# A change to a kernel

A Trainium2 kernel in raw Bass. Each change is traced through the code before it is run; then its result is given, and at the end why.

## The inputs

From the reference program:

~~~python
kernel_name = 'mk_perceiver_d2_seqx_r2_dd84e4'
~~~

The reference program's inputs, by name, type and shape:

~~~text
x: float32 [1, 512, 512]
ctx_1024: float32 [1, 8192, 512]
pos_BxS2: int32 [1, 8192]
mask_Bx1xSxS2_ik1: int32 [1, 1, 512, 8192]
L0_xattn_Wv: float32 [32, 32]
L0_xattn_Wk: float32 [32, 32]
L0_xattn_Wq: float32 [32, 32]
L0_xattn_Wo: float32 [512, 512]
L0_xattn_bo: float32 [512]
L0_attn_in_proj_w: float32 [512, 2048]
L0_attn_conv_w: float32 [1024, 4]
L0_attn_conv_b: float32 [1024]
L0_attn_x_proj_w: float32 [1024, 64]
L0_attn_dt_proj_w: float32 [32, 1024]
L0_attn_dt_proj_b: float32 [1024]
L0_attn_A_log: float32 [1024, 16]
L0_attn_D: float32 [1024]
L0_attn_out_proj_w: float32 [1024, 512]
L0_attn_ln_g: float32 [512]
L0_attn_ln_b: float32 [512]
L0_ffn_gate_w: float32 [8, 512]
L0_ffn_gate_bias: float32 [8]
L0_ffn_Wu: float32 [8, 2048, 512]
L0_ffn_bu: float32 [8, 2048]
L0_ffn_Wd: float32 [8, 512, 2048]
L0_ffn_bd: float32 [8, 512]
L0_ffn_sWu: float32 [2048, 512]
L0_ffn_sbu: float32 [2048]
L0_ffn_sWd: float32 [512, 2048]
L0_ffn_sbd: float32 [512]
L1_xattn_Wq: float32 [512, 512]
L1_xattn_Wk: float32 [512, 512]
L1_xattn_Wv: float32 [512, 512]
L1_xattn_Wo: float32 [512, 512]
L1_xattn_bo: float32 [512]
L1_attn_slope_rate: float32 [8, 1, 1]
L1_attn_qkvu_w: float32 [2048, 512]
L1_attn_qkvu_b: float32 [2048]
L1_attn_out_w: float32 [512, 512]
L1_attn_out_b: float32 [512]
L1_attn_theta: float32 [8, 1, 64]
L1_ffn_w_qkv: float32 [512, 1536]
L1_ffn_w_o: float32 [512, 512]
L1_ffn_g1: float32 [512]
L1_ffn_b1: float32 [512]
L1_ffn_wg: float32 [512, 8]
L1_ffn_w1: float32 [8, 512, 2048]
L1_ffn_bb1: float32 [8, 2048]
L1_ffn_w2: float32 [8, 2048, 512]
L1_ffn_bb2: float32 [8, 512]
L1_ffn_g2: float32 [512]
L1_ffn_b2: float32 [512]
~~~

## The kernel

This version passes the check below. Parts that the changes do not touch are left out, as marked.

~~~python
from contextlib import ExitStack
import concourse.bass as bass
from concourse import mybir
F32 = mybir.dt.float32
F32R = mybir.dt.float32r
BF16 = mybir.dt.bfloat16
F8 = mybir.dt.float8e4
I32 = mybir.dt.int32
ALU = mybir.AluOpType
ACT = mybir.ActivationFunctionType
AXIS_X = mybir.AxisListType.X
P = 128
T = 512
D = 512
S2 = 8192
TT = T // P
DT = D // P
H = 16
DH = D // H
# ... lines 20 to 29 left out
NCH = H * NKC
DIN = 1024
NST = 16
# ... lines 33 to 38 stand in the diff
NU = FF // (FU * P)
class Kernel:
    def __init__(self, nc, ins, out, ctx):
        self.nc = nc
        self.i = ins
        self.out = out
        self.ctx = ctx
        self.live, self.old, self.cleared = [], [], []
        self.ntmp = 0
        self.ident = self.sbuf(ctx, "ident", [P, P], F32)
        self.ident_big = self.sbuf(ctx, "ident_big", [P, P], BF16)
# ... lines 50 to 55 stand in the diff
    def sbuf(self, ctx, name, shape, dt):
        self.ntmp += 1
        return ctx.enter_context(self.nc.sbuf_tensor(f"{name}_{self.ntmp}", shape, dt))
    def sem(self, name, keep=False):
        self.ntmp += 1
        s = self.nc.alloc_semaphore(name=f"{name}_{self.ntmp}")
        if not keep:
            self.live.append(s)
        return s
# ... lines 65 to 75 left out
    ins = None
    for n, (lhsT, rhs) in enumerate(terms):
        ins = e.matmul(out, lhsT, rhs, start=start and n == 0, stop=stop and n == len(terms) - 1)
# ... lines 79 to 81 left out
class Constants:
    def __init__(self, k):
        self.k = k
        self.s_x, self.s_zero, self.s_ident = k.sem("s_x_loaded"), k.sem("s_ident_cleared"), k.sem("s_ident")
# ... lines 86 to 88 left out
    def pool(self, e):
        k = self.k
        e.memset(k.ident[:], 0.0).then_inc(self.s_zero, 1)
# ... lines 92 to 94 left out
        e.affine_select(out=k.ident[:], in_=k.ident[:], compare_op=ALU.not_equal, fill=1.0, base=0,
# ... lines 96 to 98 left out
class Norm:
    def __init__(self, k, ctx):
        self.k = k
        self.stats = k.sbuf(ctx, "ln_stats", [P, TT, 6], F32)
        self.mv = k.sbuf(ctx, "ln_mean_var", [P, TT, 2], F32)
        self.rstd = k.sbuf(ctx, "ln_rstd", [P, TT], F32)
        self.s_stats = k.sem("s_ln_stats")
        self.s_var = k.sem("s_ln_var")
        self.s_root = k.sem("s_ln_root")
        self.s_scaled = k.sem("s_ln_scaled")
        self.s_rec = k.sem("s_ln_rec")
        self.s_rows = k.sem("s_ln_rows")
        self.s_turned = k.sem("s_ln_turned")
        self.s_xT = k.sem("s_ln_xT")
    def dve_variance(self, v, src):
        for i in range(TT):
            v.bn_stats(self.stats[:, i, :], src[:, i, :]).then_inc(self.s_stats, 1)
        for i in range(TT):
# ... lines 117 to 122 stand in the diff
        a.activation(self.rstd[:], self.rstd[:], ACT.Sqrt).then_inc(self.s_root, 1)
    def dve_rows(self, v, dst, src):
        v.wait_ge(self.s_root, 1)
        v.reciprocal(self.rstd[:], self.rstd[:]).then_inc(self.s_rec, 1)
        v.wait_ge(self.s_rec, 1)
        for i in range(TT):
            v.tensor_scalar(dst[:, i, :], src[:, i, :], self.mv[:, i, 0:1], self.rstd[:, i:i + 1], ALU.subtract,
                            ALU.mult).then_inc(self.s_rows, 1)
    def dve_rows_gained(self, v, dst, src, gain, plus):
        for i in range(TT):
            v.scalar_tensor_tensor(out=src[:, i, :], in0=src[:, i, :], scalar=self.mv[:, i, 0:1], in1=gain,
                                   op0=ALU.subtract, op1=ALU.mult).then_inc(self.s_scaled, 1)
        v.wait_ge(self.s_root, 1)
        v.reciprocal(self.rstd[:], self.rstd[:]).then_inc(self.s_rec, 1)
        v.wait_ge(self.s_rec, 1)
        for i in range(TT):
            v.wait_ge(self.s_scaled, i + 1)
            v.scalar_tensor_tensor(out=dst[:, i, :], in0=src[:, i, :], scalar=self.rstd[:, i:i + 1], in1=plus(i),
                                   op0=ALU.mult, op1=ALU.add).then_inc(self.s_rows, 1)
    def pe_turn(self, p, src):
        p.wait_ge(self.s_rows, TT)
        for c in range(DT):
            if c >= 2:
                p.wait_ge(self.s_xT, c - 1)
            for i in range(TT):
                ins = p.transpose(self.k.bank(c % 2)[:, i * P:(i + 1) * P], src[:, i, c * P:(c + 1) * P],
                                  self.k.ident[:])
            ins.then_inc(self.s_turned, 1)
    def dve_turned(self, v, dst, gain=None):
        for c in range(DT):
            v.wait_ge(self.s_turned, c + 1)
            if gain is None:
                v.tensor_copy(dst[:, c, :], self.k.bank(c % 2)).then_inc(self.s_xT, 1)
            else:
                v.tensor_scalar(dst[:, c, :], self.k.bank(c % 2), gain[:, 0, c:c + 1], gain[:, 1, c:c + 1],
                                ALU.mult, ALU.add).then_inc(self.s_xT, 1)
# ... lines 159 to 161 left out
def prepare_context(k, mask_k, spare, m4, comb, wq0, wk0, xn, x_rows):
# ... lines 163 to 166 left out
    with ExitStack() as ctx:
# ... lines 168 to 174 left out
        norm = Norm(k, ctx)
# ... lines 176 to 183 left out
        s_whi, s_wlo = k.sem("s_w_hi"), k.sem("s_w_lo")
# ... lines 185 to 201 left out
        with nc.Block() as block:
# ... lines 203 to 255 left out
            def _(e):
                for s in range(STEPS):
# ... lines 258 to 272 left out
                    if s == 0:
                        e.wait_ge(s_wlo, 1)
# ... lines 275 to 282 left out
                    if s == 2:
# ... lines 284 to 292 left out
                        e.wait_ge(norm.s_xT, DT)
# ... lines 294 to 299 left out
            def _(e):
                for c in range(DT):
                    e.wait_ge(s_wk[c], 16)
                    e.activation(wk[0][:, c, :], w_in[0][:, c, :].bitcast(F32), ACT.Copy).then_inc(s_wkhi, 1)
                e.wait_ge(s_wv, 16)
                e.activation(wv[0][:], w_in[1][:].bitcast(F32), ACT.Copy).then_inc(s_whi, 1)
                for s in range(STEPS):
                    b = s % 2
                    for m in range(DT):
                        e.wait_ge(s_kmm, DT * s + m + 1)
                        if s == 1 and m == 0:
                            e.wait_ge(s_wlo, 1)
# ... lines 312 to 314 left out
                        e.activation(kst[b][0][:, m, :], k.bank(m), ACT.Copy).then_inc(s_khi, 1)
                    for t in range(VT):
                        e.wait_ge(s_vmm, VT * s + t + 1)
                        e.activation(vst[b][:, :, t, :], k.bank(4 + t).rearrange("p (h d) -> p h d", h=H), ACT.Copy
                                     ).then_inc(s_vcp, 1)
                    if s == 1:
                        norm.act_root(e)
            @block.vector
            def _(e):
                def split(s):
# ... lines 325 to 331 left out
                    e.tensor_tensor(cx[b][1][:], raw[b][:], cx[b][0][:].bitcast(F32), ALU.subtract).then_inc(s_cxlo, 1)
                for c in range(DT):
# ... lines 334 to 336 left out
                    e.tensor_tensor(wk[1][:, c, :], w_in[0][:, c, :].bitcast(F32), wk[0][:, c, :].bitcast(F32), ALU.subtract
                                    ).then_inc(s_wklo, 1)
                    e.wait_ge(s_cx0hi, c + 1)
                    e.tensor_tensor(cx[0][1][:, c, :], raw[0][:, c, :], cx[0][0][:, c, :].bitcast(F32), ALU.subtract
                                    ).then_inc(s_cx0lo, 1)
                e.wait_ge(s_whi, 1)
                e.tensor_tensor(wv[1][:], w_in[1][:].bitcast(F32), wv[0][:].bitcast(F32), ALU.subtract).then_inc(s_wlo, 1)
                for s in range(STEPS):
# ... lines 345 to 350 left out
                    for m in range(DT):
                        e.wait_ge(s_khi, DT * s + m + 1)
                        e.tensor_tensor(kst[b][1][:, m, :], k.bank(m), kst[b][0][:, m, :].bitcast(F32), ALU.subtract
                                        ).then_inc(s_klo, 1)
                    if s == 1:
                        e.wait_ge(base.s_x, 16)
                        norm.dve_variance(e, k.x)
                        norm.dve_rows(e, xn, k.x)
                    if s == 2:
                        e.wait_ge(s_m4, 1)
                        e.wait_ge(s_clear, 1)
                        for g in range(4):
                            rows = slice(DH * g, DH * (g + 1))
                            e.tensor_copy(m4[rows, rows], k.bank(7)[rows, rows]).then_inc(s_m4c, 1)
                        norm.dve_turned(e, k.xnT)
        k.block_over()
PAIRS = KT // 2
WAVES = KT // 4
# ... lines 369 to 374 stand in the diff
    return 2 * w + 2
def waves_done(g):
    h, p = divmod(g, PAIRS)
# ... lines 378 to 383 left out
class Banks:
    def __init__(self, banks, first, sums):
        self.bank, self.user_before = {}, {}
        self.free_at, self.used = dict.fromkeys(banks, 0), {n: -3 + j for j, n in enumerate(banks)}
        self.user = dict.fromkeys(banks)
        self._take(("rows", 0), 0, 0, first)
        for b in range(H * KT):
            h, t = divmod(b, KT)
            waves = sums.pe_waves(h)
            if t == 2 * OUT_STEP + 2 and h > 0:
                self._take(("out", h - 1), b, KT * h + OUT_BACK)
            if waves and t == 2 * wave_step(waves[0]) + 2:
                self._take(("sums", h), b, KT * h + 2 * wave_step(waves[-1]) + 6 if h + 1 < H else KT * H + 1)
            if t == 2 * ROWS_STEP + 2 and h + 1 < H:
                self._take(("rows", h + 1), b, KT * h + ROWS_BACK)
            self._take(("block", b), b, 0)
        self._take(("out", H - 1), H * KT, 0)
# ... lines 401 to 403 left out
        self.bank[user], self.user_before[user] = n, self.user[n]
        self.user[n], self.free_at[n], self.used[n] = user, back, b
class Sums:
    def __init__(self, by_dve, waves, by_dma, last_waves, last_by_dma):
        self.by_dve, self.waves, self.last_waves = by_dve, waves, last_waves
        self.dma_tiles, self.last_dma_tiles = by_dma, last_by_dma
        self.dve_adds = max(0, len(by_dve) - 1)
        self.first_two = 0 if by_dve else 1
        self.pool_adds = len(self.by_pool(0)) - self.first_two
# ... lines 413 to 420 left out
    def dma_done(self, h, p, n_dma):
        return len(self.dma_tiles) * (h // n_dma) + self.by_dma(h).index(p) + 1
    def dve_done(self, h, p):
# ... lines 424 to 429 stand in the diff
        self.row = k.sbuf(ctx, "out_bias", [P, D], F32)
        self.s_row, self.s_sum, self.s_kept = k.sem("s_out_bias"), k.sem("s_x_biased"), k.sem("s_x_kept")
    def sp_load(self, e):
        e.dma_start(self.row[:], self.bias.partition_broadcast(P)).then_inc(self.s_row, 16)
    def pool(self, e, norm):
        e.wait_ge(self.s_row, 16)
        e.wait_ge(norm.s_rows, TT)
# ... lines 437 to 443 left out
class MixedQueries:
    banks, needed, parts = (2, 3, 4, 5), {0: 2, 1: 4}, range(0, 4)
    def __init__(self, k, prob, mix):
        self.k, self.mix = k, mix
        self.dram = [k.dram(f"q_{n}_{k.ntmp}", [D, T]) for n in ("hi", "lo")]
        at = self.parts.start
        self.part = [prob[:, at + 2 * n:at + 2 * n + 2, :, :].rearrange("p n a t -> p (n a) t").bitcast(F32R) for n in range(2)]
        self.s_mm, self.s_hi, self.s_lo = k.sem("s_q_mm"), k.sem("s_q_hi"), k.sem("s_q_lo")
        self.s_out = k.sem("s_q_stored")
# ... lines 453 to 458 left out
    def sp_head(self, e, h, q_stack, s_q):
        if h == 0:
            e.wait_ge(self.s_lo, 1)
        rows = slice(h * DH, (h + 1) * DH)
# ... lines 463 to 468 left out
    def pe_chunk(self, e, c):
        e.matmul(self.k.bank(self.banks[c]), self.mix, self.k.xnT[:, c, :], start=True, stop=True).then_inc(self.s_mm, 1)
# ... lines 471 to 475 left out
    def act(self, e):
        for c in range(DT):
            e.wait_ge(self.s_mm, c + 1)
            e.activation(self.part[0][:, c, :], self.k.bank(self.banks[c]), ACT.Copy).then_inc(self.s_hi, 1)
    def dve_chunk(self, e, c):
        e.wait_ge(self.s_hi, c + 1)
        e.tensor_tensor(self.part[1][:, c, :], self.k.bank(self.banks[c]), self.part[0][:, c, :].bitcast(F32), ALU.subtract
# ... lines 483 to 490 left out
class ProjectedQueries(MixedQueries):
    banks, needed, parts = (6, 7, 0, 1), {}, range(10, 14)
    first_k = 8
    def __init__(self, k, ctx, prob, comb, x_rows):
        super().__init__(k, prob, None)
        self.comb = comb
        self.wq3 = prob[:, 0:6, :, :].rearrange("p n a t -> p (n a t)").rearrange("p (c h n) -> p c h n", c=DT, n=QROWS)
        self.wq = prob[:, 6:8, :, :].rearrange("p n a t -> p (n a) t")
        self.xn = prob[:, 8:10, :, :].rearrange("p n a t -> p (n a) t")
        self.norm = Norm(k, ctx)
        self.kept = KeptRows(k, ctx, k.i["L1_xattn_bo"], x_rows)
        self.s_wq3, self.s_wq, self.s_comb = k.sem("s_wq3"), k.sem("s_wq"), k.sem("s_comb")
# ... lines 503 to 512 left out
        ins = e.matmul(self.k.bank(self.banks[c]), self.wq[:, d, c * P:(c + 1) * P], self.k.xnT[:, d, :], start=d == 0,
                       stop=d == DT - 1)
        if d == DT - 1:
            ins.then_inc(self.s_mm, 1)
    def pe_first(self, e):
        self.norm.pe_turn(e, self.xn)
        e.wait_ge(self.s_wq, DT)
        e.wait_ge(self.norm.s_xT, DT)
# ... lines 521 to 526 left out
    def act(self, e):
        self.norm.act_root(e)
        e.wait_ge(self.s_wq3, 16)
        for c in range(DT):
            e.activation(self.wq[:, c, :].rearrange("p (h n) -> p h n", n=DH), self.wq3[:, c, :, 0:DH], ACT.Copy
                         ).then_inc(self.s_wq, 1)
        super().act(e)
    def dve_first(self, e):
        for g in range(4):
            rows = slice(g * DH, (g + 1) * DH)
            e.tensor_copy(self.comb[rows, :], self.k.ident[rows, rows]).then_inc(self.s_comb, 1)
        self.norm.dve_variance(e, self.k.x)
        self.norm.dve_rows(e, self.xn, self.k.x)
        self.norm.dve_turned(e, self.k.xnT)
# ... lines 541 to 548 left out
def cross_attention(k, ctx, lead, prob_all, den4, k_hi_lo, v_heads, wo, w_out, x_rows, comb, scale, masks, attT):
    nc = k.nc
    masked = masks is not None
    rows_m = slice(QROWS, QROWS + 2)
# ... lines 553 to 558 left out
    banks = Banks((0, 1, 7), 7, sums)
# ... lines 560 to 562 left out
    prob = [prob_all[:, n, :, :] for n in range(n_p - 2)] + [k.xnT[:, 0:2, :], k.xnT[:, 2:4, :]]
# ... lines 564 to 581 left out
    s_ddve, s_dpool, s_dsum = k.sem("s_den_dve"), k.sem("s_den_pool"), k.sem("s_den_sum")
    s_ddma = [k.sem("s_den_dma", keep=True) for _ in range(n_dma)]
    s_merge = k.sem("s_den_merged", keep=True)
# ... lines 585 to 591 stand in the diff
        return slice(c * KC, (c + 1) * KC)
    def bank_of(kind, n):
        return k.bank(banks.bank[kind, n])
    def pe_sums(h):
        return h + 1 if sums.waves else int(h + 1 == H)
    def wait_for_bank(e, kind, n):
        if banks.user_before[kind, n] is None:
            return
        kind, n = banks.user_before[kind, n]
        if kind == "block":
            e.wait_ge(s_exp, n + 1)
        elif kind == "out":
            e.wait_ge(s_dsum, n + 1)
        elif kind == "sums":
# ... lines 606 to 612 left out
    with nc.Block() as block:
        @block.sync
        def _(e):
            def load_q(h):
                rows = slice(h * DH, (h + 1) * DH)
# ... lines 618 to 621 left out
            def load_k(n):
                h, c = divmod(n, NKC)
                rows = slice(h * DH, (h + 1) * DH)
                if n >= kring:
                    e.wait_ge(s_score, 4 * (n - kring) + 4)
                elif masked and n == SLOTS_OVER_V1:
# ... lines 628 to 638 left out
            first = lead.first_k
            for n in range(first, min(kring, first + 8)):
                load_k(n)
            lead.sp_store(e)
            for n in range(first + 8, kring):
# ... lines 644 to 664 left out
        def _(e):
# ... lines 666 to 729 left out
            def sum_wave(h, w):
                first, last = sums.pe_waves(h)[0], sums.pe_waves(h)[-1]
# ... lines 732 to 800 left out
        def _(e):
            def m_hi_rows(h):
                e.wait_ge(s_topT, h + 1)
                e.activation(q_stack[h % n_q][rows_m, :], bank_of("rows", h)[rows_m, :], ACT.Copy).then_inc(s_mhi, 1)
# ... lines 805 to 827 left out
            def mask_first(b):
                wait_for_bank(e, "block", b)
                e.activation(bank_of("block", b), masks[1][:, b % KT, :], ACT.Copy, scale=BIG).then_inc(s_pre, 1)
            def take_values(h):
# ... lines 832 to 834 left out
                e.activation(o_sb[:], vbank, ACT.Copy).then_inc(s_osb, 1)
            def take_sums(h):
# ... lines 837 to 839 left out
                e.activation(den_pe, bank_of("sums", h), ACT.Copy, scale=1.0 / DH).then_inc(s_pesum, 1)
            def head_rows(h):
# ... lines 842 to 844 left out
                e.activation(attT[g, h // 4, :], out[0:DH, :], ACT.Copy).then_inc(s_att, 1)
                if h % 4 == 0 and h > 0:
                    e.wait_ge(s_div, h // 4)
                e.activation(den4[g, :], out[DH:2 * DH, :], ACT.Copy).then_inc(s_att, 1)
            lead.act(e)
            e.activation(den4[0:1, 0:1], k.ones[0:1, 0:1], ACT.Exp).then_inc(s_warm, 1)
            if masked:
                for q in range(PAIRS):
# ... lines 853 to 855 left out
                    e.activation(masks[0][:, i, 2 * c2 * KC:2 * (c2 + 1) * KC],
                                 k.psum[:, a:a + 2, :].rearrange("p b n -> p (b n)"), ACT.Copy).then_inc(s_maskq, 1)
# ... lines 858 to 876 left out
        def _(e):
# ... lines 878 to 914 left out
            def den_sum(h):
                g = slice(DH * (h % 4), DH * (h % 4) + DH)
# ... lines 917 to 922 left out
            def reciprocal(g, cols):
                e.wait_ge(s_dsum, 4 * (g + 1))
                e.reciprocal(den4[:, cols], den4[:, cols]).then_inc(s_rec, 1)
# ... lines 926 to 936 left out
            for g in range(H * PAIRS):
# ... lines 938 to 949 left out
                if h % 4 == 0 and h > 0 and p in REC_STEPS:
                    n = REC_STEPS.index(p)
                    reciprocal(h // 4 - 1, slice(n * T // RECS, (n + 1) * T // RECS))
            den_sum(H - 1)
            for i in range(TT):
                cols = slice(i * P, (i + 1) * P)
                reciprocal(H // 4 - 1, cols)
                e.wait_ge(s_rec, RECS * (H // 4 - 1) + i + 1)
                e.tensor_tensor(attT[:, DT - 1, cols], attT[:, DT - 1, cols], den4[:, cols], ALU.mult).then_inc(s_div, 1)
            e.wait_ge(s_xback, 16)
# ... lines 960 to 965 stand in the diff
            e.wait_ge(s_sign, 1)
            e.memset(lo_sign[QROWS:QROWS + 1, :], 0.0).then_inc(s_sign, 1)
            for n in range(kring):
# ... lines 969 to 1001 left out
            def divide(g):
                e.wait_ge(s_rec, RECS * (g + 1))
                e.tensor_tensor(attT[:, g, :], attT[:, g, :], den4[:], ALU.mult).then_inc(s_div, 1)
            for h in range(H):
                for p in range(PAIRS):
# ... lines 1007 to 1014 left out
                    elif p in sums.by_pool(h)[sums.first_two:]:
# ... lines 1016 to 1049 left out
def scan_inputs(k, u, zs, w_steps):
    nc = k.nc
    PAD = 3
    with ExitStack() as ctx:
        w = k.sbuf(ctx, "in_proj", [P, DT, 2 * DIN], F32)
        w_part = [k.sbuf(ctx, "in_proj_" + n, [P, DT, 2 * DIN], F32R) for n in ("hi", "lo")]
        x_part = [k.sbuf(ctx, "x_" + n, [P, DT, T], F32R) for n in ("hi", "lo")]
        xn = k.sbuf(ctx, "xn", [P, TT, D], F32)
        xm = k.sbuf(ctx, "xm", [P, TT, D], F32)
        col = k.sbuf(ctx, "ln_gb", [P, 2, DT], F32)
# ... lines 1060 to 1081 stand in the diff
                                 (w_steps.dtw, k.i["L0_attn_dt_proj_w"]), (w_steps.dtb, k.i["L0_attn_dt_proj_bC"]),
                                 (w_steps.dcol, k.i["L0_attn_DC"]),
                                 (w_steps.a, k.i["L0_attn_A_log"].rearrange("(k p) n -> p k n", p=P))):
                    e.dma_start(dst[:], src).then_inc(s_steps, 16)
                k.clear_old(e)
# ... lines 1087 to 1117 stand in the diff
                    e.wait_ge(s_taken, m + 1)
                    e.tensor_scalar(u[:, m, :], up[b][:, 0:T], cw[:, m, 0:1], None, ALU.mult).then_inc(s_conv, 1)
                    for j in range(1, 4):
                        e.wait_ge(s_conv, 4 * m + j)
                        e.scalar_tensor_tensor(out=u[:, m, :], in0=up[b][:, j:j + T], scalar=cw[:, m, j:j + 1],
# ... lines 1123 to 1129 stand in the diff
                        nu, nz = users(n - 3)
                        e.wait_ge(s_taken, nu)
                        e.wait_ge(s_silu, nz)
# ... lines 1133 to 1142 stand in the diff
                                      start=c == 0, stop=c == DT - 1)
                    ins.then_inc(s_proj, 1)
                e.wait_ge(s_steps, 80)
                for m in range(GT):
                    e.wait_ge(s_u, m + 1)
                    e.matmul(k.bank(7)[0:DTR + 2 * NST, :], w_steps.xp[:, m, :], u[:, m, :], start=m == 0,
# ... lines 1149 to 1162 stand in the diff
                    if n % 2:
                        e.activation(zs[:, m, :], k.bank(2 + n % 4), ACT.Silu).then_inc(s_silu, 1)
                        continue
                    if m >= 3:
                        e.wait_ge(s_conv, 4 * (m - 2))
                    e.activation(up[m % 3][:, PAD:], k.bank(2 + n % 4), ACT.Copy).then_inc(s_taken, 1)
                    e.wait_ge(s_conv, 4 * (m + 1))
                    e.activation(u[:, m, :], u[:, m, :], ACT.Silu, bias=cb[:, m:m + 1]).then_inc(s_u, 1)
# ... lines 1171 to 1173 left out
class StepWeights:
    def __init__(self, k, ctx):
        self.xp = k.sbuf(ctx, "x_proj", [P, GT, DTR + 2 * NST], F32)
        self.dtw = k.sbuf(ctx, "dt_proj", [DTR, DIN], F32)
        self.dtb = k.sbuf(ctx, "dt_bias", [P, GT], F32)
        self.dcol = k.sbuf(ctx, "D_col", [P, GT], F32)
        self.a = k.sbuf(ctx, "A", [P, GT, NST], F32)
POOL_C = (2, 6, 10, 14)
def scan_states(k, u, zs, w, s_half):
# ... lines 1183 to 1192 left out
    with ExitStack() as tmp:
# ... lines 1194 to 1199 left out
        s_a, s_diag, s_dbc, s_rows = k.sem("s_A"), k.sem("s_D_diag"), k.sem("s_dbc"), k.sem("s_b_c_rows")
        s_b, s_c = [[k.sem(f"s_{n}_spread") for _ in range(per)] for n in "bc"]
# ... lines 1202 to 1219 left out
        with nc.Block() as block:
            @block.sync
            def _(e):
                e.wait_ge(s_dbc, 1)
                e.dma_start(bc_rows.rearrange("(n t) -> n t", t=T), dbc[DTR:, :]).then_inc(s_rows, 16)
                e.wait_ge(s_rows, 16)
# ... lines 1226 to 1230 left out
                e.dma_start(k.xnT[:], out_w[:, 0:DT, :]).then_inc(s_half, 16)
                k.clear_old(e)
            @block.scalar
            def _(e):
                for m in range(GT):
                    e.wait_ge(s_dtmm, m + 1)
                    e.activation(du[:, m, :], k.bank(m % n_dt), ACT.Abs, bias=w.dtb[:, m:m + 1]).then_inc(s_abs, 1)
                e.wait_ge(s_abs, GT)
                e.activation(du[:], du[:], ACT.Exp, scale=-1.0).then_inc(s_expabs, 1)
                e.wait_ge(s_expabs, 1)
                e.activation(du[:, 0, :], du[:, 0, :], ACT.Ln, bias=1.0).then_inc(s_ln, 1)
                e.activation(du[:, 1:, :], du[:, 1:, :], ACT.Ln, bias=1.0).then_inc(s_ln, 1)
                e.wait_ge(s_a, 1)
                e.wait_ge(s_relu, GT)
                for n in range(last):
# ... lines 1246 to 1252 left out
                    e.activation(da(n), delta[:, m, :], ACT.Exp, scale=a[:, m, st:st + 1]).then_inc(s_da, 1)
            @block.gpsimd
            def _(e):
# ... lines 1256 to 1276 left out
                def c_states(n):
                    if n < NST:
                        e.wait_ge(s_c[n // NH], 16)
                    e.wait_ge(s_h, n + 1)
                    e.tensor_tensor(db_of(n), db_of(n), spread[1][:, n % NST, :], ALU.mult).then_inc(s_cp, 1)
                for m in range(GT):
                    e.tensor_scalar(d_diag[:, m, :], k.ident[:], w.dcol[:, m:m + 1], None, ALU.mult).then_inc(s_diag, 1)
# ... lines 1284 to 1292 left out
            def _(e):
# ... lines 1294 to 1296 left out
                def c_states(n):
                    if n < NST:
                        e.wait_ge(s_c[n // NH], 16)
# ... lines 1300 to 1346 left out
def l0_scan(k):
# ... lines 1348 to 1350 left out
    with ExitStack() as outer:
# ... lines 1352 to 1357 left out
        with ExitStack() as ctx:
            w = k.sbuf(ctx, "out_proj", [P, GT - DT, D], F32)
            s_w, s_mm, s_x = k.sem("s_out_w"), k.sem("s_out_mm"), k.sem("s_x_added")
# ... lines 1361 to 1397 left out
class Routes:
    def __init__(self, k, ctx):
        self.w01 = [k.sbuf(ctx, f"weight_{n}", [P, TT], F32) for n in range(2)]
        self.slot = [k.sbuf(ctx, f"slot_{n}", [P, TT], F32) for n in range(2)]
        self.slot_i = [k.sbuf(ctx, f"slot_int_{n}", [P, TT], I32) for n in range(2)]
        self.expert_i = k.sbuf(ctx, "spill_expert_int", [P, SPILL], I32)
class Router:
    def __init__(self, k, tmp, routes, w_gate, bias_row, softmax):
        self.k, self.to, self.w_gate, self.bias_row, self.softmax = k, routes, w_gate, bias_row, softmax
        self.s = k.sbuf(tmp, "scores", [P, TT, E], F32)
        self.before = k.sbuf(tmp, "before", [P, E, E], F32)
# ... lines 1409 to 1420 left out
        self.first = k.sbuf(tmp, "spill_first", [P, E], F32)
# ... lines 1422 to 1430 left out
        self.s_sel, self.s_count, self.s_done = k.sem("s_route_sel"), k.sem("s_route_count"), k.sem("s_route_done")
# ... lines 1432 to 1455 left out
        both = self.sel[2]
# ... lines 1457 to 1585 left out
class BiasRows:
    def __init__(self, k, tmp, cols, down_b):
        self.k, self.cols, self.down_b = k, cols, down_b
        self.up = k.dram(f"up_bias_{k.ntmp}", [2, E, FF])
        self.down = k.dram(f"down_bias_{k.ntmp}", [2, E, D])
        self.part = [k.sbuf(tmp, f"up_bias_{n}", [P, P], F32R) for n in ("hi", "lo")]
        self.down_part = [k.sbuf(tmp, f"down_bias_{n}", [E, D], F32R) for n in ("hi", "lo")]
        self.s_mm, self.s_hi, self.s_lo = k.sem("s_bias_mm"), k.sem("s_bias_hi"), k.sem("s_bias_lo")
        self.s_out = k.sem("s_bias_stored")
# ... lines 1595 to 1614 left out
class Rows:
    def __init__(self, k, src, part):
        self.src, self.part = src, part
        self.s_hi, self.s_lo = k.sem("s_rows_hi"), k.sem("s_rows_lo")
# ... lines 1619 to 1626 left out
class ExpertWeights:
    def __init__(self, k, ctx, loaded, split, raw=()):
        self.loaded, self.split = loaded, split
        self.raw = [*raw] + [k.sbuf(ctx, "weight_raw", [P, FU, D], F32) for _ in range(RAW - len(raw))]
        self.hi = [k.sbuf(ctx, "weight_hi", [P, FU, D], F32R) for _ in range(RING)]
        self.lo = [k.sbuf(ctx, "weight_lo", [P, FU, D], F32R) for _ in range(RING)]
        self.s_raw = [k.sem("s_raw", keep=True) for _ in range(RAW)]
        self.s_whi, self.s_wlo = k.sem("s_w_hi", keep=True), k.sem("s_w_lo", keep=True)
# ... lines 1635 to 1643 left out
class ExpertBiases:
    def __init__(self, k, ctx):
        self.up_b = [k.sbuf(ctx, "up_b_rows", [P, D], F32R) for _ in range(2)]
        self.down_b = [k.sbuf(ctx, "down_b_rows", [P, D], F32R) for _ in range(2)]
        self.ones2 = k.sbuf(ctx, "ones_2", [P, P], F32R)
        self.s_zero, self.s_one = k.sem("s_bias_zero"), k.sem("s_bias_ones")
        self.s_upb = [k.sem("s_up_b", keep=True) for _ in range(2)]
        self.s_downb = [k.sem("s_down_b", keep=True) for _ in range(2)]
# ... lines 1652 to 1668 left out
class SlotRows:
    def __init__(self, k, ctx, rows, route, early, first, spare):
        self.k, self.rows, self.route, self.early, self.spare = k, rows, route, early, spare
        self.pick = k.sbuf(ctx, "pick", [P, TT, GRP * P], F32R)
        self.slot_no = spare[:, 0, :]
        self.slot_in = k.sbuf(ctx, "slot_in_group", [P, NGRP, 2, TT], F32)
        self.xg = [first]
        self.s_no = k.sem("s_slot_no")
        self.s_in, self.s_pick1, self.s_pick = [k.sem(n, keep=True) for n in ("s_slot_in", "s_pick_first", "s_pick")]
        self.s_gat, self.s_xhi, self.s_xlo = [k.sem(n, keep=True) for n in ("s_slot_x_mm", "s_slot_x_hi", "s_slot_x_lo")]
    def bank(self, g, n):
        if g > 0:
            return self.k.bank(6 + n % 2)
        return self.k.bank((6, 7, 4, 5, 6, 7, 4, 5)[n] if self.early else (6 + n) % 8)
# ... lines 1683 to 1717 left out
def sparse_experts(k, ctx, slots, route, bias, biases, weights, up_w, down_w, func, acc, spare):
# ... lines 1719 to 1726 left out
    hi, lo, s_wlo = weights.hi, weights.lo, weights.s_wlo
    up_b, down_b, ones2, s_upb, s_downb = biases.up_b, biases.down_b, biases.ones2, biases.s_upb, biases.s_downb
    slot_no, xg, s_xhi, s_xlo = slots.slot_no, slots.xg, slots.s_xhi, slots.s_xlo
# ... lines 1730 to 1743 left out
    with nc.Block() as block:
        @block.sync
        def _(e):
# ... lines 1747 to 1762 left out
            for q, (kind, s) in enumerate(ORDER):
                b, u = divmod(s, NU)
                src = (up_w, down_w)[kind]
# ... lines 1766 to 1852 left out
        def _(e):
            def weight_hi(kind, s):
                q = PLACE[kind, s]
                if q >= RING:
                    e.wait_ge(s_used, q - RING + 1)
                if q >= weights.split:
                    weights.act(e, q)
# ... lines 1860 to 1950 left out
class SharedExpert:
    def __init__(self, k, ctx, up_w, down_w, up_b, down_b, acc, func, scale, tiles, x_part):
        self.k, self.up_w, self.down_w, self.up_b, self.down_b = k, up_w, down_w, up_b, down_b
        self.acc, self.func, self.scale = acc, func, scale
        self.last = NU * FU
        self.x_part = x_part
        self.raw = [tiles.raw[2 * b:2 * b + 2] for b in range(2)]
        self.part = [[[tiles.hi[2 * b + n], tiles.lo[2 * b + n]] for n in range(2)] for b in range(2)]
        self.hidden = [k.xnT[:, n, :] for n in range(3)]
        self.h_part = [[k.sbuf(ctx, f"hidden_{h}", [P, T], F32R)[:] for h in ("hi", "lo")] for _ in range(3)]
        self.s_raw = [[k.sem("s_up_raw"), k.sem("s_down_raw")] for _ in range(2)]
        self.s_whi, self.s_wlo = k.sem("s_w_hi"), k.sem("s_w_lo")
        self.s_xhi, self.s_xlo = k.sem("s_x_hi"), k.sem("s_x_lo")
        self.s_up, self.s_hid, self.s_hhi, self.s_hlo = k.sem("s_up"), k.sem("s_hidden"), k.sem("s_h_hi"), k.sem("s_h_lo")
        self.s_down, self.s_acc = k.sem("s_down"), k.sem("s_acc")
        self.s_part, self.s_bias = k.sem("s_scaled_bias"), k.sem("s_acc_biased")
# ... lines 1967 to 2061 left out
def l0_experts(k):
    with ExitStack() as outer:
        xn = k.sbuf(outer, "xn", [P, TT, D], F32)
        x_part = [k.sbuf(outer, f"x_rows_{n}", [P, TT, D], F32R) for n in ("hi", "lo")]
# ... lines 2066 to 2069 left out
        first = [k.sbuf(outer, f"x_then_slot_x_{n}", [P, DT, T], F32R)[:] for n in ("hi", "lo")]
        slots = SlotRows(k, outer, rows, to, True, first, xn)
        with ExitStack() as ctx:
# ... lines 2073 to 2080 left out
            bias = BiasRows(k, ctx, cols, down_b[:])
            ex = SharedExpert(k, ctx, k.i["L0_ffn_sWu"], k.i["L0_ffn_sWd"], up_b, shared_b[:], k.x, ACT.Gelu, 0.1,
                              weights, first)
            s_w = k.sem("s_moe0")
# ... lines 2085 to 2183 left out
def l1_linear(k):
    nc, i = k.nc, k.i
    with ExitStack() as ctx:
# ... lines 2187 to 2209 left out
        xn = k.sbuf(ctx, "xn_then_gated", [P, TT, D], F32)
        gated, sq = xn, turns
        later = ["u0", "q2", "k2", "q3", "k3", "u1", "u2", "u3"]
        norm = Norm(k, ctx)
        s_c, s_pairs = k.sem("s_linc"), k.sem("s_pairs")
        s_w = {n: k.sem("s_linw_" + n) for n in w}
# ... lines 2216 to 2222 left out
        s_omm, s_o, s_sq, s_ss, s_rs, s_root = (k.sem("s_out_mm"), k.sem("s_gated"), k.sem("s_sq"), k.sem("s_sq_sum"),
                                                k.sem("s_rs"), k.sem("s_rs_root"))
        s_proj, s_x = k.sem("s_proj"), k.sem("s_x_added")
# ... lines 2226 to 2233 left out
        with nc.Block() as blk:
# ... lines 2235 to 2270 left out
            def _(e):
# ... lines 2272 to 2363 left out
                e.wait_ge(s_w["o"], 16)
                e.wait_ge(s_o, DT)
                for m in range(TT):
                    matmuls(e, k.bank((0, 1, 4, 5)[m]), [(gated[:, c, chunk(m)], w["o"][:, c, :]) for c in range(DT)]
                            ).then_inc(s_proj, 1)
# ... lines 2369 to 2375 left out
            def _(e):
                norm.act_root(e)
                e.wait_ge(s_c, n_c)
                for ab in range(2):
                    e.activation(pairs3[head(ab), :, :], heads3[head(ab), :, ab::2], ACT.Copy).then_inc(s_pairs, 1)
# ... lines 2381 to 2383 left out
                for h in range(LH):
                    e.activation(decay[:, h, :], tril[:], ACT.Exp, scale=slope[:, h:h + 1]).then_inc(s_decay, 1)
                e.wait_ge(s_pairs, 2)
                for c in range(2):
                    for n, dst in enumerate((q, kk)):
                        e.wait_ge(s_qkmm, 2 * c + n + 1)
                        e.activation(dst[:, 0, c, :], k.bank(n), ACT.Silu, bias=bqk[:, n, c:c + 1]).then_inc(s_silu, 1)
# ... lines 2391 to 2393 left out
                def take_later(name):
                    kind, m = name[0], int(name[1])
                    e.wait_ge(s_latemm, later.index(name) + 1)
                    if kind == "u":
                        e.activation(uT[:, m, :], k.bank(7), ACT.Identity, bias=bu[:, m:m + 1]).then_inc(s_late, 1)
                    else:
                        n = "qk".index(kind)
                        e.activation((q, kk)[n][:, 0, m, :], k.bank(7), ACT.Silu, bias=bqk[:, n, m:m + 1]).then_inc(s_late, 1)
                def key_rows(c):
                    for n in range(2):
# ... lines 2404 to 2406 left out
                        e.activation(kt[c % 2][:, n, :, :], by_chunk(k.bank(n)), ACT.Copy).then_inc(s_kt, 1)
# ... lines 2408 to 2427 left out
                e.activation(rs[:], rs[:], ACT.Sqrt).then_inc(s_root, 1)
            @blk.vector
            def _(e):
                def tables():
# ... lines 2432 to 2435 left out
                    for n, shift in enumerate((PI / 2, 0.0)):
# ... lines 2437 to 2445 left out
                        e.tensor_scalar(turns[:], turns[:], MAGIC, None, ALU.subtract).then_inc(s_ang, 1)
# ... lines 2447 to 2471 left out
                def states(c):
# ... lines 2473 to 2479 left out
                    first, last, three = (part[:, n, :, :] for n in range(3))
# ... lines 2481 to 2485 left out
                    e.tensor_tensor(first, kv0, kv1, ALU.add).then_inc(s_state, 1)
                    e.tensor_tensor(last, kv2, kv3, ALU.add).then_inc(s_state, 1)
                    e.wait_ge(s_state, 7 * c + 2)
                    e.tensor_tensor(three, first, kv2, ALU.add).then_inc(s_state, 1)
                    e.tensor_tensor(to[0], last, kv1, ALU.add).then_inc(s_state, 1)
                    e.scalar_tensor_tensor(out=to[1], in0=kv0, scalar=ex, in1=last, op0=ALU.mult, op1=ALU.add
                                           ).then_inc(s_state, 1)
                    e.scalar_tensor_tensor(out=to[2], in0=first, scalar=ex, in1=kv3, op0=ALU.mult, op1=ALU.add
                                           ).then_inc(s_state, 1)
                    e.wait_ge(s_state, 7 * c + 3)
                    e.tensor_scalar(to[3], three, ex, None, ALU.mult).then_inc(s_state, 1)
                norm.dve_variance(e, k.x)
                norm.dve_rows(e, xn, k.x)
                norm.dve_turned(e, k.xnT)
                e.wait_ge(s_idx, 1)
                e.wait_ge(s_pairs, 2)
                tables()
# ... lines 2503 to 2522 left out
                e.wait_ge(s_root, 1)
                e.reciprocal(rs[:], rs[:]).then_inc(s_rs, 1)
                e.wait_ge(s_rs, 2)
                for m in range(TT):
                    e.wait_ge(s_proj, m + 1)
# ... lines 2528 to 2531 left out
NG = 4
NS, NB = 5, NG + 3
# ... lines 2534 to 2537 left out
def causal_attention(k, ctx, xn, loads):
# ... lines 2539 to 2542 left out
    stack = {kind: k.sbuf(ctx, f"{kind}_stack", [QROWS, 2, NG, T], F32R) for kind in "qk"}
# ... lines 2544 to 2549 left out
    norm = Norm(k, ctx)
    s_w, s_causal = k.sem("s_ffnw"), k.sem("s_causal")
# ... lines 2552 to 2554 left out
    s_turn, s_tdve, s_tact = k.sem("s_turned"), k.sem("s_probT_dve"), k.sem("s_probT_act")
    s_val, s_att, s_moved = k.sem("s_values"), k.sem("s_att"), k.sem("s_att_moved")
    scale = DH ** -0.5
# ... lines 2558 to 2567 left out
    def wait_for_stack(e, c):
        e.wait_ge(s_stack[c % 2], 5 * NG * 16 * (c // 2 + 1))
        e.wait_ge(s_klow[c % 2], NG * 16 * (c // 2 + 1))
# ... lines 2571 to 2574 left out
    def stack_rows(e, kind, c, rows, done):
        e.wait_ge(s_clo, of_qk.index(f"{kind}{c}") + 1)
        if c >= 2:
            e.wait_ge(s_score, NG * TT * (c - 1))
# ... lines 2579 to 2583 left out
    with nc.Block() as block:
        @block.sync
        def _(e):
            e.dma_start(w[:], i["L1_ffn_w_qkv"].rearrange("(k p) n -> p k n", p=P)).then_inc(s_w, 16)
            for dst, src, sem in loads:
                e.dma_start(dst, src).then_inc(sem, 16)
# ... lines 2590 to 2593 left out
            for b in range(2):
                e.wait_ge(s_stack[b], 5 * NG * 16 * 2)
        @block.gpsimd
        def _(e):
# ... lines 2598 to 2605 left out
            e.tensor_copy(k.xnT[:, 0, :], att0[:]).then_inc(s_moved, 1)
        @block.tensor
        def _(e):
            def piece(name, d):
# ... lines 2610 to 2615 left out
                else:
                    first = "qk".index(kind) * D + m * P
# ... lines 2618 to 2756 left out
def causal_and_experts(k, hh, gain2, x_part, to):
    nc, i = k.nc, k.i
    with ExitStack() as outer:
# ... lines 2760 to 2762 left out
        xn = k.sbuf(outer, "xn", [P, TT, D], F32)
# ... lines 2764 to 2776 left out
        with ExitStack() as ctx:
            norm = Norm(k, ctx)
            route = Router(k, ctx, to, gw, None, True)
            bias = BiasRows(k, ctx, cols, down_b)
            s_proj, s_o, s_xb = k.sem("s_o_mm"), k.sem("s_o_added"), k.sem("s_x_plus_b2")
# ... lines 2782 to 2834 left out
def l1_ffn(k):
    nc, i = k.nc, k.i
    with ExitStack() as outer:
        hh = k.sbuf(outer, "h", [P, TT, D], F32)
        gain2 = k.sbuf(outer, "g2", [P, D], F32)
        x_part = [k.sbuf(outer, f"h_rows_{n}", [P, TT, D], F32R) for n in ("hi", "lo")]
# ... lines 2841 to 2880 left out
    ctx = a["ctx_1024"][0]
# ... lines 2882 to 2929 left out
~~~

## The check

Each version is built for the chip and then run in the instruction-level simulator with its race detector on. The run must end, and the outputs must be finite and agree with the reference within bounds. A version can fail by a data race, a semaphore race, a deadlock, NaN or inf, wrong values, a read of memory that it has not written, or a refusal by the build. The simulator fills memory that was never written with NaN and refuses most reads of bytes that still belong to an earlier tile.

## Change 1, to the kernel above

~~~diff
--- before.py
+++ after.py
@@ -33,6 +33,7 @@
 DTR = 32
 GT = DIN // P
 NH = 4
+GC = 256
 LH = 8
 LD = D // LH
 FU = 4
@@ -50,6 +51,7 @@
         self.ones = self.sbuf(ctx, "ones", [P, P], F32)
         self.x = self.sbuf(ctx, "x", [P, TT, D], F32)
         self.xnT = self.sbuf(ctx, "xnT", [P, DT, T], F32)
+        self.x_stats = self.sbuf(ctx, "x_stats", [P, TT, 6], F32)
         self.psum = ctx.enter_context(nc.psum_tensor("psum", [P, 8, 512], F32))
     def bank(self, n):
         return self.psum[:, n, :]
@@ -117,6 +119,11 @@
             v.wait_ge(self.s_stats, i + 1)
             v.bn_aggr(self.mv[:, i, :], self.stats[:, i, :]).then_inc(self.s_stats, 1)
         v.wait_ge(self.s_stats, 2 * TT)
+        v.tensor_scalar(self.rstd[:], self.mv[:, :, 1], 1e-5, None, ALU.add).then_inc(self.s_var, 1)
+    def dve_variance_from(self, v, stats):
+        for i in range(TT):
+            v.bn_aggr(self.mv[:, i, :], stats[:, i, :]).then_inc(self.s_stats, 1)
+        v.wait_ge(self.s_stats, TT)
         v.tensor_scalar(self.rstd[:], self.mv[:, :, 1], 1e-5, None, ALU.add).then_inc(self.s_var, 1)
     def act_root(self, a):
         a.wait_ge(self.s_var, 1)
@@ -369,6 +376,7 @@
 OUT_STEP, OUT_BACK = 18, 42
 ROWS_STEP, ROWS_BACK = PAIRS - 3, KT
 SLOTS_OVER_V1 = 12
+EPS = 1e-5
 RECS = 8
 REC_STEPS = range(OUT_STEP + 2, OUT_STEP + 2 + RECS)
 def wave_step(w):
@@ -424,6 +432,37 @@
         return self.dve_adds * h + max(1, self.by_dve.index(p))
     def pool_done(self, h, p):
         return self.pool_adds * h + max(1, self.by_pool(h).index(p) + 1 - self.first_two)
+class TwiceNorm:
+    def __init__(self, k, ctx):
+        self.k = k
+        self.mv = k.sbuf(ctx, "ln_mean_var", [P, TT, 2], F32)
+        self.rstd = k.sbuf(ctx, "ln_rstd_once_twice", [P, 2, TT], F32)
+        self.s_mv, self.s_var, self.s_root, self.s_rec = (k.sem("s_ln_mean_var"), k.sem("s_ln_var"), k.sem("s_ln_root"),
+                                                         k.sem("s_ln_rec"))
+        self.s_twice, self.s_once, self.s_turned = k.sem("s_ln_twice"), k.sem("s_ln_once"), k.sem("s_ln_turned")
+    def dve_variance(self, v):
+        for i in range(TT):
+            v.bn_aggr(self.mv[:, i, :], self.k.x_stats[:, i, :]).then_inc(self.s_mv, 1)
+        v.wait_ge(self.s_mv, TT)
+        v.tensor_scalar(self.rstd[:, 0, :], self.mv[:, :, 1], EPS, None, ALU.add).then_inc(self.s_var, 1)
+        v.tensor_scalar(self.rstd[:, 1, :], self.mv[:, :, 1], 1.0 + EPS, EPS * EPS, ALU.mult, ALU.add).then_inc(self.s_var, 1)
+    def act_root(self, a):
+        a.wait_ge(self.s_var, 2)
+        a.activation(self.rstd[:], self.rstd[:], ACT.Sqrt).then_inc(self.s_root, 1)
+    def dve_root(self, v):
+        v.wait_ge(self.s_root, 1)
+        v.reciprocal(self.rstd[:], self.rstd[:]).then_inc(self.s_rec, 1)
+        v.wait_ge(self.s_rec, 1)
+    def dve_rows(self, v, dst, times, s_done):
+        for i in range(TT):
+            v.tensor_scalar(dst[:, i, :], self.k.x[:, i, :], self.mv[:, i, 0:1], self.rstd[:, times, i:i + 1], ALU.subtract,
+                            ALU.mult).then_inc(s_done, 1)
+    def pe_turn(self, p, src, banks):
+        p.wait_ge(self.s_twice, TT)
+        for c in range(DT):
+            for i in range(TT):
+                ins = p.transpose(self.k.bank(banks[c])[:, i * P:(i + 1) * P], src[:, i, c * P:(c + 1) * P], self.k.ident[:])
+            ins.then_inc(self.s_turned, 1)
 class KeptRows:
     def __init__(self, k, ctx, bias, rows):
         self.k, self.bias, self.rows = k, bias, rows
@@ -585,7 +624,7 @@
     s_osb, s_head, s_att, s_rec = k.sem("s_o_sb"), k.sem("s_head_out"), k.sem("s_att"), k.sem("s_den_rec")
     s_maskT, s_maskq = k.sem("s_mask_turned"), k.sem("s_mask_q_done")
     s_div, s_sumw, s_pesum, s_dhalf = k.sem("s_divided"), k.sem("s_sum_wave"), k.sem("s_pe_sum"), k.sem("s_den_sum_half")
-    s_proj, s_xadd = k.sem("s_proj"), k.sem("s_x_added")
+    s_proj, s_xadd, s_xstats = k.sem("s_proj"), k.sem("s_x_added"), k.sem("s_x_stats")
     vbank = k.bank(6)
     LAST_SUM = PAIRS - 1 - LEAD
     def chunk_cols(c):
@@ -960,6 +999,8 @@
             for i in range(TT):
                 e.wait_ge(s_proj, i + 1)
                 e.tensor_tensor(k.x[:, i, :], k.x[:, i, :], k.bank(2 + i), ALU.add).then_inc(s_xadd, 1)
+                e.wait_ge(s_xadd, i + 1)
+                e.bn_stats(k.x_stats[:, i, :], k.x[:, i, :]).then_inc(s_xstats, 1)
         @block.gpsimd
         def _(e):
             e.memset(lo_sign[rows_m, :], -1.0).then_inc(s_sign, 1)
@@ -1060,22 +1101,29 @@
         cw = k.sbuf(ctx, "conv_w", [P, GT, 4], F32)
         cb = k.sbuf(ctx, "conv_b", [P, GT], F32)
         up = [k.sbuf(ctx, "u_pad", [P, PAD + T], F32) for _ in range(3)]
-        first, second = Norm(k, ctx), Norm(k, ctx)
-        s_w = [k.sem("s_in_proj") for _ in range(DT)]
+        norm = TwiceNorm(k, ctx)
+        turn_banks = (0, 1, 6, 7)
+        NG = DIN // GC
+        s_w = [k.sem("s_in_proj") for _ in range(NG)]
+        s_col, s_xT, s_wloz = k.sem("s_gain"), k.sem("s_x_turned"), k.sem("s_w_lo_first_z")
         s_steps, s_u = k.sem("s_step_weights"), k.sem("s_u")
         s_c, s_pad = k.sem("s_cols"), k.sem("s_padded")
-        s_whi, s_wlo, s_wlo3 = k.sem("s_w_hi"), k.sem("s_w_lo"), k.sem("s_w_lo_last")
+        s_whi, s_wlo = k.sem("s_w_hi"), k.sem("s_w_lo")
         s_xhi, s_xlo = k.sem("s_x_hi"), k.sem("s_x_lo")
         s_proj, s_taken, s_conv, s_silu = k.sem("s_proj"), k.sem("s_u_taken"), k.sem("s_conv"), k.sem("s_silu")
         def users(n):
             return (n + 1) // 2, n // 2
+        def part_of(tile, g, z=slice(0, 2)):
+            return tile[:].rearrange("p c (z n) -> p c z n", z=2)[:, :, z, g * GC:(g + 1) * GC]
+        in_w = k.i["L0_attn_in_proj_w"].rearrange("(c p) (z n) -> p c z n", p=P, z=2)
         with nc.Block() as block:
             @block.sync
             def _(e):
-                for c in range(DT):
-                    e.dma_start(w[:, c, :], k.i["L0_attn_in_proj_w"][c * P:(c + 1) * P, :]).then_inc(s_w[c], 16)
-                e.dma_start(col[:, 0, :], k.i["L0_attn_ln_gC"]).then_inc(s_c, 16)
-                e.dma_start(col[:, 1, :], k.i["L0_attn_ln_bC"]).then_inc(s_c, 16)
+                e.dma_start(col[:, 0, :], k.i["L0_attn_ln_gC"]).then_inc(s_col, 16)
+                e.dma_start(col[:, 1, :], k.i["L0_attn_ln_bC"]).then_inc(s_col, 16)
+                for g in range(NG):
+                    for z in range(2):
+                        e.dma_start(part_of(w, g, z), in_w[:, :, z, g * GC:(g + 1) * GC]).then_inc(s_w[g], 16)
                 e.dma_start(cw[:], k.i["L0_attn_conv_w"].rearrange("(k p) n -> p k n", p=P)).then_inc(s_c, 16)
                 e.dma_start(cb[:], k.i["L0_attn_conv_bC"]).then_inc(s_c, 16)
                 for dst, src in ((w_steps.xp, k.i["L0_attn_x_proj_w"].rearrange("(k p) n -> p k n", p=P)),
@@ -1087,31 +1135,38 @@
                 e.wait_ge(s_steps, 80)
             @block.gpsimd
             def _(e):
-                for c in range(DT - 1):
-                    e.wait_ge(s_whi, c + 1)
-                    e.tensor_tensor(w_part[1][:, c, :], w[:, c, :], w_part[0][:, c, :].bitcast(F32), ALU.subtract
-                                    ).then_inc(s_wlo, 1)
                 for b in range(3):
                     e.memset(up[b][:, 0:PAD], 0.0).then_inc(s_pad, 1)
+                e.wait_ge(s_whi, 1)
+                e.tensor_tensor(part_of(w_part[1], 0, 0), part_of(w, 0, 0), part_of(w_part[0], 0, 0).bitcast(F32), ALU.subtract
+                                ).then_inc(s_wlo, 1)
+                for g in range(1, NG):
+                    e.wait_ge(s_whi, g + 2)
+                    for z in range(2):
+                        e.tensor_tensor(part_of(w_part[1], g, z), part_of(w, g, z), part_of(w_part[0], g, z).bitcast(F32),
+                                        ALU.subtract).then_inc(s_wlo, 1)
             @block.vector
             def _(e):
-                first.dve_variance(e, k.x)
-                first.dve_rows(e, xn, k.x)
-                e.wait_ge(first.s_rows, TT)
-                second.dve_variance(e, xn)
-                second.dve_rows(e, xm, xn)
-                e.wait_ge(s_c, 64)
-                second.dve_turned(e, k.xnT, gain=col)
+                norm.dve_variance(e)
+                norm.dve_root(e)
+                norm.dve_rows(e, xm, 1, norm.s_twice)
+                e.wait_ge(s_col, 32)
                 for c in range(DT):
+                    e.wait_ge(norm.s_turned, c + 1)
+                    e.tensor_scalar(k.xnT[:, c, :], k.bank(turn_banks[c]), col[:, 0, c:c + 1], col[:, 1, c:c + 1], ALU.mult,
+                                    ALU.add).then_inc(s_xT, 1)
                     e.wait_ge(s_xhi, c + 1)
+                    e.wait_ge(s_xT, c + 1)
                     e.tensor_tensor(x_part[1][:, c, :], k.xnT[:, c, :], x_part[0][:, c, :].bitcast(F32), ALU.subtract
                                     ).then_inc(s_xlo, 1)
-                c = DT - 1
-                e.wait_ge(s_whi, DT)
-                e.tensor_tensor(w_part[1][:, c, :], w[:, c, :], w_part[0][:, c, :].bitcast(F32), ALU.subtract
-                                ).then_inc(s_wlo3, 1)
+                e.wait_ge(s_whi, 2)
+                e.tensor_tensor(part_of(w_part[1], 0, 1), part_of(w, 0, 1), part_of(w_part[0], 0, 1).bitcast(F32), ALU.subtract
+                                ).then_inc(s_wloz, 1)
+                norm.dve_rows(e, xn, 0, norm.s_once)
                 for i in range(TT):
+                    e.wait_ge(norm.s_once, i + 1)
                     e.tensor_tensor(k.x[:, i, :], k.x[:, i, :], xn[:, i, :], ALU.add)
+                e.wait_ge(s_c, 32)
                 e.wait_ge(s_pad, 3)
                 for m in range(GT):
                     b = m % 3
@@ -1123,7 +1178,7 @@
                                                in1=u[:, m, :], op0=ALU.mult, op1=ALU.add).then_inc(s_conv, 1)
             @block.tensor
             def _(e):
-                second.pe_turn(e, xm)
+                norm.pe_turn(e, xm, turn_banks)
                 for n in range(2 * GT):
                     m = n // 2 + GT * (n % 2)
                     if n >= 4:
@@ -1133,10 +1188,10 @@
                     for c in range(DT):
                         if n == 0:
                             e.wait_ge(s_xlo, c + 1)
-                            if c < DT - 1:
-                                e.wait_ge(s_wlo, c + 1)
-                            else:
-                                e.wait_ge(s_wlo3, 1)
+                        if n < 2 and c == 0:
+                            e.wait_ge((s_wlo, s_wloz)[n], 1)
+                        elif n % 4 == 0 and c == 0:
+                            e.wait_ge(s_wlo, n // 2 + 1)
                         cols = slice(m * P, (m + 1) * P)
                         ins = matmuls(e, k.bank(2 + n % 4), [(w_part[a][:, c, cols], x_part[x][:, c, :])
                                                              for a, x in ((0, 0), (0, 1), (1, 0))],
@@ -1149,14 +1204,23 @@
                              stop=m == GT - 1)
             @block.scalar
             def _(e):
-                first.act_root(e)
-                for c in range(DT):
-                    e.wait_ge(s_w[c], 16)
-                    e.activation(w_part[0][:, c, :], w[:, c, :], ACT.Copy).then_inc(s_whi, 1)
-                second.act_root(e)
-                e.wait_ge(second.s_xT, DT)
-                for c in range(DT):
-                    e.activation(x_part[0][:, c, :], k.xnT[:, c, :], ACT.Copy).then_inc(s_xhi, 1)
+                def weight_hi(g, z):
+                    e.wait_ge(s_w[g], 32)
+                    e.activation(part_of(w_part[0], g, z), part_of(w, g, z), ACT.Copy).then_inc(s_whi, 1)
+                def x_hi(c):
+                    e.wait_ge(norm.s_turned, c + 1)
+                    e.activation(x_part[0][:, c, :], k.bank(turn_banks[c]), ACT.Identity, scale=col[:, 0, c:c + 1],
+                                 bias=col[:, 1, c:c + 1]).then_inc(s_xhi, 1)
+                norm.act_root(e)
+                e.wait_ge(s_col, 32)
+                x_hi(0)
+                x_hi(1)
+                weight_hi(0, 0)
+                x_hi(2)
+                x_hi(3)
+                weight_hi(0, 1)
+                for g in range(1, NG):
+                    weight_hi(g, slice(0, 2))
                 for n in range(2 * GT):
                     m = n // 2
                     e.wait_ge(s_proj, n + 1)
~~~

### Trace

1. Hunks in order.
 - `GC = 256`: a new width.
 - `k.x_stats`: [P, 4, 6] F32, 96 bytes per partition, kept for the whole kernel.
 - `dve_variance_from`: added to `Norm`; no printed line calls it.
 - `EPS` and `TwiceNorm`: tiles `mv` and `rstd` [P, 2, TT], seven semaphores, row, root and turn methods.
 - `s_xstats` in `cross_attention`, with a `bn_stats` after each residual add.
 - `scan_inputs`: two `Norm` objects become one `TwiceNorm`; banks (0, 1, 6, 7) take the turned rows; weights load by column group; SP, Pool, DVE, PE and ACT streams are rewritten.

2. Space and names. `scan_inputs` drops two sets of 96 + 32 + 16 = 144 bytes and gains 32 + 32 = 64, so it shrinks locally by 224 against the global 96. Other blocks grow by 96 bytes; their totals are left out. Sixteen `Norm` semaphores leave `scan_inputs` and seven return, plus `s_col`, `s_xT` and `s_wloz` in place of `s_wlo3`. `NG = DIN // GC` is 4, so `s_w` stays at four. No shortage shows.

3. Who writes `x_stats`? In `cross_attention`, trip i = 0: the add on `k.x[:, 0, :]` increments `s_xadd`, `e.wait_ge(s_xadd, 1)` holds, then `bn_stats` reads the finished row. Trip i = 3 waits for 4. The explicit wait matters, since the Trainium skill, on the Vector engine, says the drain does not make a same-engine read after a write safe. `scan_inputs` is a later block, and the same block boundary carries `k.x` itself. The driver that orders the layers is left out. The first `Norm` in `prepare_context` still computes its own statistics.

4. Is the algebra right? Previously `xn` was normalised once and `xm` twice. With variance v, the second variance is v/(v+eps), so the combined factor is 1/sqrt(v + eps(v + eps)) = 1/sqrt(v(1+eps) + eps²). The line `1.0 + EPS, EPS * EPS, ALU.mult, ALU.add` gives exactly that under the root, with the mean unchanged. The residual uses `rstd[:, 0]`. Values agree.

5. Root chain. Four `bn_aggr` raise `s_mv` to 4, which DVE awaits. Two `tensor_scalar` raise `s_var` to 2; ACT waits for 2, then takes `Sqrt` over [P, 2, 4] and raises `s_root`. DVE waits for 1, takes the reciprocal and waits for `s_rec`. `dve_rows(e, xm, 1, norm.s_twice)` raises `s_twice` to 4, and PE waits for `TT`. Every read has its producer's wait.

6. DMA counts. `s_col` receives 2 × 16 = 32; both readers wait for 32. Each `s_w[g]` receives two DMAs, 32, and `weight_hi` waits for the full 32, so partial counts cannot satisfy it. `s_c` now holds only `cw` and `cb`, 32, matching the moved wait. The source `in_w[:, :, z, ...]` and destination are both [128, 4, 256].

7. Weight parts by hand. ACT raises `s_whi` to 1 for (0, 0), 2 for (0, 1), then 3, 4 and 5 for g = 1, 2, 3. Pool waits for 1, then g + 2 = 3, 4, 5: right. `s_wlo` becomes 1, then 3, 5, 7. DVE waits for 2 before (0, 1) and raises `s_wloz`.
 PE: n = 0 uses m = 0 and waits `s_wlo` 1; n = 1 uses m = 8 and waits `s_wloz` 1; n = 2 and 3 use m = 1 and 9, the same group of 256 columns. n = 4 uses m = 2, group 1, waits 3. n = 12 uses m = 6, group 3, waits 7. n = 15 uses m = 15, group 3. The high parts precede their low parts, so they are covered too.

8. Can the streams lock? ACT finishes `x_hi` and all `weight_hi` before its projection loop; these need only PE's turns and the loads. DVE needs `s_xhi` and `s_whi`. Pool's memsets precede its weight work. PE's first projection needs `s_xlo` and `s_wlo`, neither depending on a projection. No cycle appears.

9. Operands. `part_of` with both z values has three free dimensions at most. Pool reads only SBUF. The ACT scale and bias are [P, 1] columns of `col`. `x_hi` rounds gain times row plus bias to F32R; `xnT` holds the DVE form and the difference goes into the low part, so a small rounding difference is absorbed.

10. The turned banks have two readers now. The old ACT line read `k.xnT` after `second.s_xT`; only DVE read the bank. Now for c = 0, PE raises `s_turned` to 1 after four transposes into bank 0. DVE runs `e.wait_ge(norm.s_turned, 1)` then `e.tensor_scalar(k.xnT[:, 0, :], k.bank(turn_banks[0]), ...)`. ACT runs `e.wait_ge(norm.s_turned, 1)` then `e.activation(x_part[0][:, 0, :], k.bank(turn_banks[0]), ACT.Identity, ...)`. Does anything order these two?
 - DVE's `e.wait_ge(s_xhi, 1)` stands after its bank read.
 - ACT never waits for `s_xT`.
 - `s_col` precedes both and orders neither.

 So both engines start on all 128 partitions of bank 0 from the same increment. The PSUM page of the Trainium skill states that ScalarE and VectorE may not be on one bank and quadrant together, reads against reads included, and that such a pair raises a collision and returns wrong data.

11. Other trips. For c = 1, bank 1, DVE first finishes the low part of c = 0 while ACT may go straight on, so overlap depends on timing. The last trip, c = 3 on bank 7, has the same missing edge. By contrast, `MixedQueries` puts `e.wait_ge(s_hi, c + 1)` before the second reader of its bank, and `prepare_context` does so with `s_khi`. The suspicion stands.

12. Remaining places. Bank 7 is written again by PE after `s_u`, which follows `s_conv` from DVE, itself after `s_xT` 4; closed. The residual waits `s_once` i + 1 before adding; closed. Banks 2 to 5 do not meet the turn banks.

13. Weighing. Arithmetic, counts and weight order hold. The only fault is the unordered ACT and DVE access to banks 0, 1, 6 and 7, with bank 0 released to both by one increment. If the checker counts two reads as a bank conflict, it is met at the first turned chunk. The doubt is whether it does, since the data would otherwise be right. The forecast is a PSUM bank conflict.

Verdict before the run: it fails with a data race (chance of passing: 38 in 100).

### Result

The version failed with a data race.

~~~text
PsumBankConflict: PSUM bank conflict (core 0): Activation READ(psum) and the earlier DVE READ(psum) both use PSUM bank 0, partitions 0-31, and nothing orders them: the earlier instruction is DVE instruction #1354 and engine Activation is only synchronized with DVE instructions through #1353.
Prior Instruction I-17009 : DVE TensorScalarPtr wait:S[s_ln_turned_180]>=1 out=[dt.float32@xnT_5_set:[[2048, 128], [1, 512]]] in=[dt.float32@psum_set:[[4096, 128], [1, 512]], dt.float32@ln_gb_166_set:[[8, 128], [1, 1]], dt.float32@ln_gb_166_set+4:[[8, 128], [1, 1]]] op0=AluOpType.mult reverse0=False op1=AluOpType.add reverse1=False apply_transpose=False is_tensor_scalar_addr=False is_scalar_tensor_tensor=False is_tensor_tensor_scan=False negate_second_output=False  update:S[s_x_turned_186]++1
Current Instruction I-17375 : ACT Activation wait:S[s_ln_turned_180]>=1 out=[dt.float32r@x_hi_162_set:[[2048, 128], [1, 512]]] in=[dt.float32@psum_set:[[4096, 128], [1, 512]], dt.float32@ln_gb_166_set+4:[[8, 128], [1, 1]], dt.float32@ln_gb_166_set:[[8, 128], [1, 1]], 0] func=ActivationFunctionType.Identity  update:S[s_x_hi_194]++1
~~~

## Trying a fix

Step 10 found it: DVE instruction #1354 reads bank 0 into `xnT`, Activation I-17375 reads it into `x_hi_162`, and Activation knows DVE only through #1353. One repair orders all four banks: DVE's existing `s_xhi` wait must precede its bank read, as in `MixedQueries`.

~~~diff
--- before.py
+++ after.py
@@ -1154,7 +1154,7 @@
                 for c in range(DT):
                     e.wait_ge(norm.s_turned, c + 1)
+                    e.wait_ge(s_xhi, c + 1)
                     e.tensor_scalar(k.xnT[:, c, :], k.bank(turn_banks[c]), col[:, 0, c:c + 1], col[:, 1, c:c + 1], ALU.mult,
                                     ALU.add).then_inc(s_xT, 1)
-                    e.wait_ge(s_xhi, c + 1)
                     e.wait_ge(s_xT, c + 1)
                     e.tensor_tensor(x_part[1][:, c, :], k.xnT[:, c, :], x_part[0][:, c, :].bitcast(F32), ALU.subtract
~~~

For each c, DVE now starts its bank read only after `x_hi(c)` has finished, so the pair is ordered on banks 0, 1, 6 and 7. No count or tile changes. No lock follows: after `act_root`, ACT needs only `s_col`, `s_turned` and weight loads before `x_hi(3)`, none of them behind this DVE loop. The remaining risk is a second fault later in the rewritten streams, which the early stop would have hidden; a pass is likely. Chance of passing: 86 in 100.

The patched version passed the check.

The pass confirms that ordering the two reads removes the conflict, and no second fault shows; the patched version was not run on a chip. The patch cures the fault and keeps both direct bank reads; the two reads of one bank can no longer overlap. DVE's read of chunk 2 now also stands behind `weight_hi(0, 0)`, as its read of chunk 3 already did through the old wait for `s_xhi` 3. "must precede its bank read" is too strong: an ACT wait for `s_xT` c + 1 before its read would order the pair too.

## Why change 1 failed

The rule comes from the PSUM page of the Trainium skill, which bars two engines from one bank and quadrant at once, reads against reads included; the message shows that the checker applies it to unordered reads. Before the change only DVE read the turned bank; ACT waited `e.wait_ge(second.s_xT, DT)` and read `k.xnT`.

The result on a chip would be at risk whenever the two reads overlap: the page measures ScalarE-read with VectorE-read raising the collision, and says that colliding readers mostly get wrong data. This kernel on a chip: not run.

The trace in hindsight. Step 10 decided it, and step 11 rightly extends the missing edge to the other turn banks; the message shows bank 0 only, and the patched version orders the pair on all four. The doubt in step 13, whether the checker counts two reads as a conflict, is settled: the message says READ against READ. Step 3 took the order of the layers from a driver that is left out, and step 2 left other blocks' totals open; the patched version passed with both as they were. No second fault showed.

To carry over. When a change makes a second engine read a PSUM bank directly instead of an SBUF copy, look for a wait that orders the two readers wherever they share a quadrant of the bank; a shared wait on the producer does not, and two reads that overlap there collide too.
